# A change to a kernel

A Trainium2 kernel in raw Bass. Each change is traced through the code before it is run; then its result is given, and at the end why.

## The inputs

The reference program's inputs, by name, type and shape:

~~~text
x: float32 [4, 1024, 256]
ctx_1024: float32 [4, 77, 256]
L0_xattn_Wq: float32 [256, 256]
L0_xattn_Wk: float32 [256, 256]
L0_xattn_Wv: float32 [256, 256]
L0_xattn_Wp: float32 [256, 256]
L0_ffn_router_w: float32 [8, 256]
L0_ffn_w1: float32 [8, 256, 1024]
L0_ffn_w2: float32 [8, 1024, 256]
L1_xattn_Wv: float32 [16, 16]
L1_xattn_Wk: float32 [16, 16]
L1_xattn_Wq: float32 [16, 16]
L1_xattn_Wo: float32 [256, 256]
L1_xattn_bo: float32 [256]
L1_ffn_U1: float32 [256, 64]
L1_ffn_V1: float32 [64, 1024]
L1_ffn_b1: float32 [1024]
L1_ffn_U2: float32 [1024, 64]
L1_ffn_V2: float32 [64, 256]
L1_ffn_b2: float32 [256]
~~~

## The kernel

This version passes the check below. Parts that the changes do not touch are left out, as marked.

~~~python
import numpy as np
import concourse.bass as bass
from concourse import mybir
from contextlib import ExitStack
F32 = mybir.dt.float32
F16 = mybir.dt.float16
BF16 = mybir.dt.bfloat16
I32 = mybir.dt.int32
ACT = mybir.ActivationFunctionType
ALU = mybir.AluOpType
AX = mybir.AxisListType
ds = bass.ds
P = 128
B, S, D = 4, 1024, 256
KEYS = 77
HEADS = 16
HD = D // HEADS
NT = B * S // P
TB = S // P
DC = D // P
# ... lines 21 to 24 left out
E, HID = 8, 1024
# ... lines 26 to 29 left out
WSCALE = 64.0
# ... lines 31 to 34 left out
NEG = -1e30
# ... lines 36 to 45 left out
FIRST_CHUNKS, LENT_CHUNKS = 24, 18
def constants():
# ... lines 48 to 65 left out
    late = NEG * (k[None, None, :] > 16 * i[:, None, None] + j[None, :, None])
# ... lines 67 to 80 left out
def flat(i, n):
    return slice(i * n, (i + 1) * n)
def after(eng, sem, value):
    if isinstance(value, int) and value <= 0:
        return
    eng.wait_ge(sem, value)
def apart(eng, sem, value, passed):
    eng.wait_ge(sem, value)
    if not isinstance(value, int):
        eng.sem_inc(passed, 1)
class Place:
    def __init__(self, nc, ctx):
        self.nc, self.ctx = nc, ctx
    def sb(self, name, shape, dt=F32):
        return self.ctx.enter_context(self.nc.sbuf_tensor(name, shape, dt))
    def bank(self, name, dt=F32):
        return self.ctx.enter_context(self.nc.psum_tensor(name, [P, 2048 // (4 if dt == F32 else 2)], dt))
    def sem(self, name):
        return self.ctx.enter_context(self.nc.semaphore(name))
class Lent:
    def __init__(self, G, at):
        self.G, self.at = G, at
    def sb(self, name, shape, dt=F32):
        n = 1
        for d in shape[1:]:
            n *= d
        size = n * (2 if dt == F32 else 1)
        assert self.at + size <= E * 8 * HID, name
        v = self.G["experts"][0:shape[0], self.at:self.at + size]
        self.at += size
        if dt == F32:
            v = v.bitcast(F32)
        names = "abcde"[:len(shape) - 1]
        return v.rearrange(f"p ({' '.join(names)}) -> p {' '.join(names)}", **dict(zip(names, shape[1:])))
def prepare(nc, A, G):
    with ExitStack() as ctx:
        L, Q = Place(nc, ctx), Lent(G, 0)
# ... lines 118 to 127 left out
        k0 = Q.sb("k0", [P, 2, DC, B * KEYS], F16)
        copies = Q.sb("copies", [P, 8, 8, HD], F16)
        upper, lower = Q.sb("upper", [P, 8, P], F16), Q.sb("lower", [P, 8, P], F16)
        rw = Q.sb("rw", [E, D])
        wx = Q.sb("wx", [P, DC, D + E])
# ... lines 133 to 139 stand in the diff
        s_k, s_kc, s_wo, s_copies, s_rows, s_mean = (
            L.sem(f"p_{n}") for n in ("k", "kc", "wo", "copies", "rows", "mean"))
# ... lines 142 to 157 left out
        at = 0
# ... lines 159 to 165 left out
        with nc.Block() as block:
            @block.sync
            def _(sp):
# ... lines 169 to 177 left out
                sp.dma_start(G["wp"][:, :, 0:D], A["L0_xattn_Wp"].rearrange("(c p) n -> p c n", p=P)).then_inc(s_w, 16)
# ... lines 179 to 211 left out
                nc.gpsimd.tensor_copy(G["late"][:, :], first("latekeys")[0:37, :])
# ... lines 213 to 248 left out
                            last = nc.tensor.transpose(ps[:, flat(c, P)], G["wp"][:, i, flat(c, P)], ident)
# ... lines 250 to 342 left out
                        last = nc.vector.tensor_copy(G["wp"][:, i, D:D + E], ps[:, 0:E])
# ... lines 344 to 360 left out
def expert_chunk(A, ch):
# ... lines 362 to 364 left out
    at = e * HID + (kk - DC) * (HID // 2)
# ... lines 366 to 381 left out
def attend_first(nc, A, G):
    GROUPS = NT // 4
    CONVERT = dict(zip([-5, -4, -2, 0, 2, 4, 6, 8, 10, 12, 14, 16, 18, 20, 22, 24, 26, 28], range(LENT_CHUNKS)))
    assert len(CONVERT) == LENT_CHUNKS
    with ExitStack() as ctx:
        L = Place(nc, ctx)
        Q = G["lent"]
# ... lines 389 to 395 stand in the diff
        ve1, rstd1 = L.sb("ve1_0", [P, 2, 1]), G["rstd1"]
        lx = L.sb("lx_0", [P, NT, E])
        qcat = L.sb("qcat_0", [P, 4, HEADS, HR], F16)
        qT = L.sb("qT_0", [P, 2, 8, P], F16)
        rec = L.sb("rec_0", [P, 2, HEADS])
        t_ps, q_ps, v_ps = L.bank("t_ps_0"), L.bank("q_ps_0"), L.bank("v_ps_0")
# ... lines 402 to 404 left out
        sT_ps = ctx.enter_context(nc.psum_tensor("sT_ps_0", [P, 2, 512], F32))
        x_in, w_in = G["x_in"], G["w_in"]
        w2 = x[:, :, :].rearrange("p n d -> p (n d)").rearrange("p (i n) -> p i n", i=2)
        w2_in = [L.sem(f"w2_in{i}_0") for i in range(2)]
# ... lines 409 to 413 left out
        t_bank = lambda n: turned_ps[n % 2] if n in REST else t_ps[:, 0:D]
        p_bank = lambda n: proj_ps[n % 2] if n in REST else q_ps[:, 0:D + E]
        xr_in, stored = ([L.sem(f"{n}{i}_0") for i in range(2)] for n in ("xr_in", "stored"))
        ch, var_ok, rstd_ok, rows_done, xT_ok, q_done, qhi_ok, hi2_ok, qlo_ok, lx_ok, lx_out, lx_in = (
            L.sem(f"{n}_0") for n in ("ch", "var_ok", "rstd_ok", "rows_done", "xT_ok", "q_done", "qhi_ok", "hi2_ok",
                                      "qlo_ok", "lx_ok", "lx_out", "lx_in"))
# ... lines 420 to 428 stand in the diff
        STEPS = range(-5, NT + 1)
        REST = range(NT - 4, NT)
        tile = lambda n: 0 <= n < NT
        upto = lambda n: min(max(n, 0), NT)
        with nc.Block() as block:
            @block.sync
            def _(sp):
# ... lines 436 to 439 left out
                def residual(g, r):
                    after(sp, x1_ok, 4 * (g - 1) + 2 * r + 2)
                    rows = A["x"].rearrange("b (g t j a r) d -> b g r a t j d", g=2, t=32, j=2, a=4, r=2)
                    for a in range(4):
                        sp.dma_start(xr[flat(a, 32), flat(r, 2), :], rows[g // 2, g % 2, r, a, :, :, :]).then_inc(xr_in[r], 16)
# ... lines 445 to 500 left out
            def _(pool):
                def diagonal(f, i):
                    b, heads = f // 8, ds((4 * (f % 4) + 2 * i) * KEYS, 2 * KEYS)
# ... lines 504 to 515 left out
                def deviation(n):
                    pool.wait_ge(var1_ok, n + 1)
                    nc.gpsimd.tensor_scalar(ve1[:, n % 2, :], mv1[:, n % 4, 1:2], EPS, None, ALU.add).then_inc(ve1_ok, 1)
# ... lines 519 to 521 left out
                for k in STEPS:
                    f = k + 3
                    if tile(k + 4):
                        if k == -4:
                            pool.wait_ge(v_ok, 1)
# ... lines 527 to 532 left out
                    if tile(k + 5):
                        n = k + 5
                        pool.wait_ge(var_ok, n + 1)
                        nc.gpsimd.tensor_scalar(ve[:, n % 2, :], mv[:, n % 4, 1:2], EPS, None, ALU.add).then_inc(ve_ok, 1)
# ... lines 537 to 542 left out
            def _(pe):
                mm = nc.tensor.matmul
                def heads_out(n, k):
                    g = n // 4
                    pe.wait_ge(oe_ok, max(4 * g + 4, upto(k - 1)))
# ... lines 548 to 553 left out
                    last.then_inc(o_done, 1)
                def scores_by_key(k, qh):
# ... lines 556 to 559 left out
                    late = g % 2 == 0
                    for q2 in range(2):
                        q = 2 * qh + q2
                        for r in range(2):
                            last = mm(sT_ps[0:KEYS, r, flat(q2, 256)],
                                      G["kcat"][0][flat(r, HR), g // 2, ds((4 * hq + q) * KEYS, KEYS)],
                                      qT[flat(r, HR), k % 2, :, flat(q, 32)], start=q2 == 0, stop=not late and q2 == 1)
                    if late:
                        for r in range(2):
                            last = mm(sT_ps[0:KEYS, r, :].rearrange("p (a t) -> p a t", t=32)[:, :, 0:5],
                                      G["latekey"][:, :], G["queryid"][:, r, :, :], start=False, stop=True)
# ... lines 571 to 577 stand in the diff
                    last.then_inc(qh_done, 1)
                def scores(f, c):
                    if c == 0:
                        pe.wait_ge(qhT_ok, f + 1)
                        pe.wait_ge(bd_ok, 2 * f + 2)
                    after(pe, max_ok, 2 * f + c)
                    late = f // 4 % 2 == 0
                    for q in range(4):
                        for h in range(2):
                            last = mm(s_ps[flat(q, 32), h, 0:CH], qhT[flat(h, 64), f % 2, c, flat(q, 32)],
                                      bd[flat(h, 64), f % 2, q, :, :].rearrange("p j k -> p (j k)"), start=True, stop=not late)
                    if late:
                        for h in range(2):
                            own = slice(32 * h, 32 * h + 5)
                            last = mm(s_ps[:, h, 0:CH], G["early"][own, :], G["late"][own, flat(2 * c + h, CH)],
                                      start=False, stop=True)
                    last.then_inc(s_done, 1)
                def heads_transposed(n, k):
                    pe.wait_ge(o_ok, n + 1)
                    after(pe, xT_ok, upto(k + 6))
# ... lines 598 to 604 stand in the diff
                def values(k):
                    g, hq = k // 4, k % 4
                    pe.wait_ge(exp_ok, 2 * k + 2)
                    after(pe, oe_ok, k)
                    after(pe, o_ok, upto(k - 3))
                    if k == 0:
                        pe.wait_ge(v_ok, 1)
                    for q in range(4):
                        last = mm(v_ps[32 * q:32 * q + VW, :], G["v0"][:, g // 2, 4 * hq + q, :],
# ... lines 614 to 624 stand in the diff
                    pe.wait_ge(qlo_ok, f + 1)
                    pe.wait_ge(hi2_ok, f + 1)
# ... lines 627 to 631 left out
                    last.then_inc(qT_done, 1)
                def rows_transposed(f, k):
# ... lines 634 to 640 stand in the diff
                def queries(f, k):
                    pe.wait_ge(xT_ok, f + 1)
                    after(pe, lx_ok, f)
                    after(pe, lo_ok, upto(k - 6))
# ... lines 645 to 681 left out
            def _(act):
# ... lines 683 to 686 left out
                def high(f):
# ... lines 688 to 692 left out
                    nc.scalar.activation(qhi[:, f % 2, :], q_ps[:, 0:D], ACT.Copy, scale=rstd[:, f % 4, :]).then_inc(qhi_ok, 1)
                def weights(c):
                    if c in LATE:
                        act.wait_ge(w2_in[LATE[c]], 16)
                    else:
                        act.wait_ge(w_in[c % 2], 16 * (c // 2 + (1 if c < LENT_CHUNKS + 4 else 0)))
                    if c == LENT_CHUNKS:
                        act.wait_ge(v_done, NT)
# ... lines 701 to 705 left out
                        act.wait_ge(s_done, 2 * NT)
                    nc.scalar.activation(high_of(G, c), staging(c), ACT.Copy, scale=WSCALE).then_inc(whi_ok, 1)
# ... lines 708 to 714 stand in the diff
                        high(k + 4)
                    if tile(k + 3):
# ... lines 717 to 719 left out
                        nc.scalar.activation(qhT[:, f % 2, :, :], qh_ps.rearrange("p (c t) -> p c t", c=DC), ACT.Copy) \
# ... lines 721 to 723 left out
                    if tile(k + 5):
# ... lines 725 to 727 left out
                        nc.scalar.activation(xT[:, f % 2, :], t_ps[:, 0:D], ACT.Copy).then_inc(xT_ok, 1)
                    if k in CONVERT:
                        weights(CONVERT[k])
                    if tile(k - 1):
                        n = k - 1
                        act.wait_ge(v_done, n + 1)
                        after(act, o_done, 4 * (n // 4 - 1))
                        nc.scalar.activation(oTu[:, n % 8, :], v_ps[:, :], ACT.Copy).then_inc(oe_ok, 1)
# ... lines 736 to 745 left out
                for i, n in enumerate(REST):
                    heads(n)
                    weights(LENT_CHUNKS + i)
                weights(LENT_CHUNKS + 4)
                weights(LENT_CHUNKS + 5)
            @block.vector
# ... lines 752 to 757 stand in the diff
                    after(dve, qT_done, f - 3)
                    nc.vector.scalar_tensor_tensor(qcat[:, f % 4, :, HD:2 * HD],
                                                   q_ps[:, 0:D].rearrange("p (h e) -> p h e", e=HD), rstd[:, f % 4, :],
                                                   hi, ALU.mult, ALU.subtract).then_inc(qlo_ok, 1)
                    nc.vector.tensor_copy(lx[:, f, :], q_ps[:, D:D + E]).then_inc(lx_ok, 1)
                def statistics(row, i, st, m, sem, at, done):
                    nc.vector.bn_stats(st[:, i, :], row).then_inc(sem, 1)
                    dve.wait_ge(sem, at + 1)
# ... lines 766 to 772 left out
                def heads(n):
                    by_head = v_bank(n).rearrange("p (h e) -> p h e", e=32)
                    dve.wait_ge(o_done, n + 1)
                    nc.vector.reciprocal(rec[:, n % 2, :], by_head[:, :, HD]).then_inc(rec_ok, 1)
                    dve.wait_ge(rec_ok, n + 1)
                    after(dve, oT_done, n - 1)
                    nc.vector.tensor_tensor(o[:, n % 2, :].rearrange("p (h e) -> p h e", e=HD), by_head[:, :, 0:HD],
                                            rec[:, n % 2, :, None].broadcast_to([P, HEADS, HD]), ALU.mult).then_inc(o_ok, 1)
                def result(n):
# ... lines 782 to 789 stand in the diff
                def weights(c, part=slice(0, HID)):
                    dve.wait_ge(whi_ok, c + 1)
                    nc.vector.scalar_tensor_tensor(low_of(G, c)[:, part], staging(c)[:, part], WSCALE, high_of(G, c)[:, part],
                                                   ALU.mult, ALU.subtract).then_inc(wlo_ok, 2 * (part.stop - part.start) // HID)
                def normed_result(n):
                    dve.wait_ge(rstd1_ok, n + 1)
                    nc.vector.tensor_scalar(xn[:, n % 4, :], x1[:, n % 4, :], mv1[:, n % 4, 0:1], rstd1[:, n:n + 1],
                                            ALU.subtract, ALU.mult).then_inc(xn_ok, 1)
                for k in STEPS:
# ... lines 799 to 812 left out
                        statistics(x[:, f % 8, :], f % 4, stats, mv, ch, f, var_ok)
                    if k in CONVERT:
# ... lines 815 to 820 stand in the diff
                        weights(CONVERT[k], flat(1, HID // 2))
                heads(NT - 4)
                result(NT - 5)
# ... lines 824 to 830 stand in the diff
                    result_statistics(n)
                    normed_result(n - 1)
                    weights(LENT_CHUNKS + 1 + i)
                normed_result(NT - 1)
                weights(LENT_CHUNKS + 5)
def allocate(nc, ctx):
    L = Place(nc, ctx)
    keys = L.sb("keys", [P, 2, B, HK], F16)
    return {
        "keys": keys, "khi": [keys[:, 0, :, :]] * 2, "kcat": [keys[:, 1, :, :]], "klo1": keys[:, 1, :, :],
        "dve_passed": L.sem("dve_passed"), "pool_passed": L.sem("pool_passed"),
# ... lines 842 to 848 stand in the diff
        "tile_expert": L.sb("tile_expert", [1, ET], I32),
        "mrows16": L.sb("mrows16", [P, 4, KEYS], F16),
    }
def allocate_first(nc, ctx, G):
    L = Place(nc, ctx)
    G["early"], G["late"] = L.sb("early", [37, P], BF16), L.sb("late", [37, HEADS * KEYS], BF16)
# ... lines 855 to 860 stand in the diff
    G["qhi"], G["qhT"] = Q.sb("qhi_0", [P, 2, D], F16), Q.sb("qhT_0", [P, 2, DC, P], F16)
    G["bd"], G["w"] = Q.sb("bd_0", [P, 2, 4, 4, KEYS], F16), Q.sb("w_0", [P, 2, HID])
    G["x_in"], G["w_in"] = [L.sem(f"x_in{i}_0") for i in range(2)], [L.sem(f"w_in{i}_0") for i in range(2)]
def route(nc, A, G):
    Q = NT // 8
    with ExitStack() as ctx:
        L = Place(nc, ctx)
# ... lines 868 to 874 left out
        nb, ends, base, single, rest, last, split, jump = (
            L.sb(f"{n}_r", [P, E]) for n in ("nb", "ends", "base", "single", "rest", "last", "split", "jump"))
# ... lines 877 to 892 left out
        w_in = [L.sem(f"w_in{i}_r") for i in range(WB)]
        whi_ok, wlo_ok = L.sem("whi_ok_r"), L.sem("wlo_ok_r")
        CHUNKS = 4 * E - FIRST_CHUNKS
        rank_ps, tot_ps, tab_ps = L.bank("rank_ps"), L.bank("tot_ps"), L.bank("tab_ps")
        ch, s_shift, s_exp, s_both, s_cnt, s_hot, s_ids, s_tile, s_tab = (
            L.sem(f"{n}_r") for n in ("ch", "shift", "exp", "both", "cnt", "hot", "ids", "tile", "tab"))
        col = lambda n: G["const"][:, CC[n][0]:CC[n][1]]
        with nc.Block() as block:
# ... lines 901 to 907 left out
            def _(act):
                def weights(c):
                    act.wait_ge(w_in[c % WB], 16 * (c // WB + 1))
                    nc.scalar.activation(high_of(G, FIRST_CHUNKS + c), w[:, c % WB, :], ACT.Copy, scale=WSCALE).then_inc(whi_ok, 1)
# ... lines 912 to 1045 left out
def experts(nc, A, G):
    with ExitStack() as ctx:
        L = Place(nc, ctx)
# ... lines 1049 to 1073 left out
        with nc.Block() as block:
# ... lines 1075 to 1109 left out
            def _(pe):
# ... lines 1111 to 1124 left out
                def step(k):
                    more = k + 1 < ET
                    at, W_ = places[k], width(k)
# ... lines 1128 to 1171 left out
            def _(act):
                def rows(k):
                    act.wait_ge(xT_done, k + 1)
                    after(act, up_done, k * QS)
                    nc.scalar.activation(xT[0][:, :, 0:width(k)], xT_ps[:, :].rearrange("p (c t) -> p c t", c=DC)[:, :, 0:width(k)],
                                         ACT.Copy).then_inc(xhi_ok, 1)
                def step(k, more):
                    for q in range(QS):
                        act.wait_ge(up_done, k * QS + q + 1)
                        after(act, hlo_ok, k * QS + q - 1)
                        nc.scalar.activation(h[:, q % 2, 0:2 * width(k)], up_ps[q][:, 0:2 * width(k)], ACT.Gelu,
                                             scale=1 / WSCALE).then_inc(gelu_ok, 1)
# ... lines 1184 to 1187 left out
                    for n in range(width(k) // P):
                        nc.scalar.activation(y[:, n, :], y_ps[n][:, 0:D], ACT.Copy, scale=1 / WSCALE).then_inc(y_ok, 1)
# ... lines 1190 to 1192 left out
            def _(dve):
                def rows(k):
                    dve.wait_ge(xhi_ok, k + 1)
                    nc.vector.tensor_tensor(xT[1][:, :, 0:width(k)], xT_ps[:, :].rearrange("p (c t) -> p c t", c=DC)[:, :, 0:width(k)],
                                            xT[0][:, :, 0:width(k)], ALU.subtract).then_inc(xlo_ok, 1)
                def step(k, more):
                    for q in range(QS):
# ... lines 1200 to 1204 left out
                        nc.vector.tensor_tensor(hh[1][own], h[own], hh[0][own], ALU.subtract).then_inc(hlo_ok, 1)
# ... lines 1206 to 1209 left out
def attend(nc, A, G):
    GROUPS = NT // 4
    with ExitStack() as ctx:
        L = Place(nc, ctx)
# ... lines 1214 to 1223 left out
        mT = L.sb("mT_a", [P, 2, 4 * P], F16)
        prob = L.sb("prob_a", [KEYS, 2, 4, 4 * P])
        oTu = L.sb("oTu_a", [P, 8, 4 * P])
        rec = L.sb("rec_a", [P, 2, HEADS])
        o = L.sb("o_a", [P, 2, D])
        oT = L.sb("oT_a", [P, 2, D])
# ... lines 1230 to 1236 stand in the diff
        y_in = [L.sem(f"y_in{i}_a") for i in range(4)]
        bo_in, xb_ok, xa_ok, x2_ok, ch, var_ok, rstd_ok, shift_ok, xh_ok = (
            L.sem(f"{n}_a") for n in ("bo_in", "xb_ok", "xa_ok", "x2_ok", "ch", "var_ok", "rstd_ok", "shift_ok", "xh_ok"))
        t_done, hi_ok, lo_ok, s_done, max_ok, mc_ok, mT_done, mT_ok = (
            L.sem(f"{n}_a") for n in ("t_done", "hi_ok", "lo_ok", "s_done", "max_ok", "mc_ok", "mT_done", "mT_ok"))
        v_ok, sT_done, exp_ok, v_done, oe_ok, o_done, rec_ok, o_ok, oT_done, oT_ok, pr_done, x3_ok = (
            L.sem(f"{n}_a") for n in ("v_ok", "sT_done", "exp_ok", "v_done", "oe_ok", "o_done", "rec_ok", "o_ok", "oT_done",
# ... lines 1244 to 1248 left out
        REST = range(NT - 4, NT)
        tile = lambda n: 0 <= n < NT
        EARLY = range(5)
        unit = G["f"]
        heads_bank = lambda n: sT_ps[:, n % 4, :] if n in REST else v_ps[:, :]
        turned_bank = lambda n: s_ps[:, 0:D] if n in REST and n % 2 else t_ps
        result_bank = lambda n: v_ps[:, 0:D] if n in REST and n % 2 else pr_ps
        with nc.Block() as block:
            @block.sync
            def _(sp):
                sp.dma_start(bo[:, :], A["L1_xattn_bo"][None, :].broadcast_to([P, D])).then_inc(bo_in, 16)
                for f in range(NT):
# ... lines 1261 to 1263 left out
                    sp.dma_start(x[:, f % 4, :], A["x1"][f * P:(f + 1) * P, :]).then_inc(x_in[f % 4], 16)
                sp.wait_ge(G["ff_in"], 16 * FF_LOADS)
            @block.gpsimd
            def _(pool):
                def gather(f):
                    after(pool, x2_ok, f - 3)
                    b, s = f // TB, f % TB
                    for n, y in enumerate((y1, y2)):
                        pool.indirect_dma_start(
                            out=y[:, f % 4, :], out_offset=None, in_=A["y"],
                            in_offset=bass.IndirectOffsetOnAxis(ap=G["slots_t"][:, s, n, b:b + 1], axis=0)) \
                            .then_inc(y_in[f % 4], 16)
# ... lines 1276 to 1281 stand in the diff
                for f in range(NT):
                    if f + 3 < NT:
                        gather(f + 3)
                    pool.wait_ge(var_ok, f + 1)
                    nc.gpsimd.tensor_tensor(rstd[:, f % 4, :], ve[:, f % 4, :], G["neghalf"][:, :], ALU.pow) \
                        .then_inc(rstd_ok, 1)
# ... lines 1288 to 1296 stand in the diff
            def _(pe):
                mm = nc.tensor.matmul
                def unit_transposed(pair):
                    pe.wait_ge(unit.xh_ok, 2 * pair + 2)
                    pe.wait_ge(o_ok, NT - 3 + pair)
                    for c in range(DC):
                        for i in range(2):
                            last = nc.tensor.transpose(sT_ps[:, pair, flat(2 * c + i, P)], unit.xh[:, 2 * pair + i, flat(c, P)], ident)
                    last.then_inc(unit.t_done, 1)
# ... lines 1306 to 1312 stand in the diff
                        last = nc.tensor.transpose(heads_bank(n)[:, flat(j, P)], oTu[:, (4 * g + j) % 8, flat(n % 4, P)], ident)
                    last.then_inc(o_done, 1)
                def scores(f, i):
                    b = f // TB
                    if i == 0:
                        pe.wait_ge(hi_ok, f + 1)
                    after(pe, max_ok, 4 * f if f in EARLY else 4 * f + i)
                    mm(sT_ps[:, i, 0:CH] if f in EARLY else s_ps[:, 0:CH], xhi[:, f // 4 % 3, i // 2, flat(f % 4, P)],
# ... lines 1321 to 1339 stand in the diff
                            w, v = ((G["khi"][1][rows, b, keys], xhi[rows, slot, c, :]),
                                    (G["khi"][1][rows, b, keys], xlo[rows, slot, c, :]),
                                    (G["klo1"][rows, b, keys], xhi[rows, slot, c, :]),
                                    (mrows[rows, 2 * c + i, :], mT[rows, g % 2, :]))[term]
                            last = mm(sT_ps[0:KEYS, r, :], w, v, start=term == 0, stop=term == 3)
                            if term == 3 and r % 2:
                                last.then_inc(sT_done, 1)
                def values(k):
                    g, c, i = k // 4, k % 4 // 2, k % 2
                    pe.wait_ge(exp_ok, 2 * k + 2)
                    if k == 0:
                        pe.wait_ge(v_ok, 1)
# ... lines 1352 to 1356 left out
                    last.then_inc(v_done, 1)
                def heads_transposed(n):
                    pe.wait_ge(o_ok, n + 1)
                    pe.wait_ge(lo_ok, min(n + 11, NT))
                    if n in REST:
                        pe.wait_ge(max_ok, 4 * NT)
                        pe.wait_ge(oT_ok, max(n - 1, NT - 4))
                    for c in range(DC):
                        last = nc.tensor.transpose(turned_bank(n)[:, flat(c, P)], o[:, n % 2, flat(c, P)], ident)
                    last.then_inc(oT_done, 1)
# ... lines 1367 to 1372 stand in the diff
                def rows_transposed(f):
                    pe.wait_ge(xh_ok, f + 1)
                    after(pe, lo_ok, f)
                    after(pe, oT_ok, min(f - 10, NT))
# ... lines 1377 to 1379 left out
                for k in STEPS:
# ... lines 1381 to 1383 left out
                    if f in EARLY:
                        for i in range(4):
                            scores(f, i)
                    late = tile(f) and f not in EARLY
                    if late:
# ... lines 1389 to 1396 stand in the diff
                        values(k - 1)
                    if late:
                        scores(f, 2)
# ... lines 1400 to 1417 left out
            def _(act):
                def high(f):
                    act.wait_ge(t_done, f + 1)
                    after(act, sT_done, 8 * (f // 4 - 2))
                    nc.scalar.activation(xhi[:, f // 4 % 3, :, flat(f % 4, P)],
                                         t_ps.rearrange("p (c t) -> p c t", c=DC), ACT.Copy).then_inc(hi_ok, 1)
# ... lines 1424 to 1433 left out
                def values_out(k):
                    act.wait_ge(v_done, k + 1)
                    after(act, o_done, 4 * (k // 4 - 1))
                    nc.scalar.activation(oTu[:, k % 8, :], v_ps[:, :], ACT.Copy).then_inc(oe_ok, 1)
                def heads(n):
                    act.wait_ge(oT_done, n + 1)
                    after(act, pr_done, n - 1)
                    nc.scalar.activation(oT[:, n % 2, :], turned_bank(n), ACT.Copy).then_inc(oT_ok, 1)
                def unit_rows_out(pair):
                    act.wait_ge(unit.t_done, pair + 1)
                    nc.scalar.activation(unit.xhT[:, 0, :, flat(pair, 2 * P)], sT_ps[:, pair, :].rearrange("p (c t) -> p c t", c=DC),
                                         ACT.Copy).then_inc(unit.xhT_ok, 1)
# ... lines 1446 to 1472 left out
            def _(dve):
                nc.vector.memset(mcat[:, :, :], 0.0)
                nc.vector.memset(v_ps[:, :], 0.0).then_inc(v_ok, 1)
                def rows(f):
# ... lines 1477 to 1479 left out
                    nc.vector.scalar_tensor_tensor(xa[:, f % 2, :], y1[:, i, :], G["cw_t"][:, s, 0, b:b + 1], x[:, i, :],
                                                   ALU.mult, ALU.add).then_inc(xa_ok, 1)
                    dve.wait_ge(xa_ok, f + 1)
                    nc.vector.scalar_tensor_tensor(X[:, f, :], y2[:, i, :], G["cw_t"][:, s, 1, b:b + 1], xa[:, f % 2, :],
                                                   ALU.mult, ALU.add).then_inc(x2_ok, 1)
# ... lines 1485 to 1489 left out
                    nc.vector.tensor_scalar(ve[:, i, :], mv[:, i, 1:2], EPS, None, ALU.add).then_inc(var_ok, 1)
                def low(f):
                    dve.wait_ge(hi_ok, f + 1)
                    place = (slice(None), f // 4 % 3, slice(None), flat(f % 4, P))
                    nc.vector.tensor_tensor(xlo[place], t_ps.rearrange("p (c t) -> p c t", c=DC), xhi[place],
                                            ALU.subtract).then_inc(lo_ok, 1)
# ... lines 1496 to 1505 left out
                def maxima(g):
                    dve.wait_ge(max_ok, 16 * g + 16)
                    after(dve, mT_done, g)
# ... lines 1509 to 1518 stand in the diff
                                            rec[:, n % 2, :, None].broadcast_to([P, HEADS, HD]), ALU.mult).then_inc(o_ok, 1)
                def result(n):
                    dve.wait_ge(pr_done, n + 1)
                    dve.wait_ge(xb_ok, n + 1)
                    nc.vector.tensor_tensor(X[:, n, :], result_bank(n), X[:, n, :], ALU.add).then_inc(x3_ok, 1)
                def expand():
                    dve.wait_ge(G["ff_in"], 16 * FF_LOADS)
                    nc.vector.tensor_scalar(G["w1h"][:, 0, :], G["w1"][:, :], WSCALE, None, ALU.mult).then_inc(unit.w1h_ok, 1)
                    dve.wait_ge(unit.w1h_ok, 1)
                    nc.vector.scalar_tensor_tensor(G["w1h"][:, 1, :], G["w1"][:, :], WSCALE, G["w1h"][:, 0, :],
                                                   ALU.mult, ALU.subtract).then_inc(unit.w1h_ok, 1)
                for k in STEPS:
                    f, n = k + 5, k - 5
# ... lines 1532 to 1543 stand in the diff
                    if late:
                        maximum(f, 2)
                    if tile(n):
                        result(n)
                    if late:
# ... lines 1549 to 1553 left out
                    if QUARTERS - 3 <= k <= QUARTERS:
                        unit_rows(nc, dve, G, k - QUARTERS + 3)
# ... lines 1556 to 1565 stand in the diff
class First:
    pass
def unit_rows(nc, dve, G, n):
# ... lines 1569 to 1573 left out
    nc.vector.tensor_scalar(f.ve[:, i, :], f.mv[:, i, 1:2], EPS, None, ALU.add).then_inc(f.var_ok, 1)
# ... lines 1575 to 1578 left out
def unit_normed(nc, dve, G, n):
# ... lines 1580 to 1582 left out
    nc.vector.tensor_scalar(f.xh[:, n % 4, :], G["X"][:, n, :], f.mv[:, n % 4, 0:1], f.rstd[:, n % 4, :],
                            ALU.subtract, ALU.mult).then_inc(f.xh_ok, 1)
# ... lines 1585 to 1594 left out
def allocate_last(nc, ctx, G):
    L = Place(nc, ctx)
# ... lines 1597 to 1601 left out
    G["ff_in"] = L.sem("ff_in")
# ... lines 1603 to 1606 left out
    G["f"].ch, G["f"].var_ok, G["f"].rstd_ok, G["f"].xh_ok, G["f"].t_done, G["f"].xhT_ok, G["f"].w1h_ok = (
        L.sem(f"{n}_f") for n in ("ch", "var_ok", "rstd_ok", "xh_ok", "t_done", "xhT_ok", "w1h_ok"))
def feed_forward(nc, A, G):
    UNITS, U, MS = NT // 4, 4 * P, HID // P
    with ExitStack() as ctx:
        L = Place(nc, ctx)
# ... lines 1613 to 1630 left out
        with nc.Block() as block:
# ... lines 1632 to 1641 left out
            def _(pool):
                def biased(n):
                    pool.wait_ge(xh_ok, n + 1)
                    nc.gpsimd.tensor_tensor(X[:, n, :], X[:, n, :], b2[:, :], ALU.add).then_inc(b2_ok, 1)
# ... lines 1646 to 1782 left out
        G = allocate(nc, ctx)
# ... lines 1784 to 1811 left out
~~~

## The check

Each version is built for the chip and then run in the instruction-level simulator with its race detector on. The run must end, and the outputs must be finite and agree with the reference within bounds. A version can fail by a data race, a semaphore race, a deadlock, NaN or inf, wrong values, a read of memory that it has not written, or a refusal by the build. The simulator fills memory that was never written with NaN and refuses most reads of bytes that still belong to an earlier tile.

## Change 1, to the kernel above

~~~diff
--- before.py
+++ after.py
@@ -133,7 +133,7 @@
         mean = Q.sb("mean", [P, P])
         wpT = Q.sb("wpT", [P, DC, D])
         wo1, wo1p = Q.sb("wo1", [P, DC, D]), Q.sb("wo1p", [P, DC, D])
-        assert Q.at <= LENT_CHUNKS * 2 * HID
+        assert Q.at <= (LENT_CHUNKS - 1) * 2 * HID
         bank = ctx.enter_context(nc.psum_tensor("prep_ps", [P, 8, 512], F32))
         s_in, s_const, s_w, s_lw = L.sem("p_in"), L.sem("p_const"), L.sem("p_w"), L.sem("p_lw")
         s_pe, s_act, s_dve, s_v = L.sem("p_pe"), L.sem("p_act"), L.sem("p_dve"), L.sem("p_v")
@@ -389,7 +389,8 @@
         x, w, xT, qhi, qhT, bd, prob = (G[n] for n in ("x", "w", "xT", "qhi", "qhT", "bd", "prob"))
         oTu = Q.sb("oTu_0", [P, 8, 512])
         xr, x1, xn = (at.sb(f"{n}_0", [P, 4, D]) for n, at in (("xr", Q), ("x1", L), ("xn", L)))
-        o, oT = L.sb("o_0", [P, 2, D]), Q.sb("oT_0", [P, 2, D])
+        o, oT = L.sb("o_0", [P, 2, D]), Q.sb("oT_0", [P, 2, 2, D], F16)
+        wps = L.sb("wps_0", [P, 2, DC, D + E], F16)
         stats, mv = L.sb("stats_0", [P, 4, 6]), L.sb("mv_0", [P, 4, 2])
         ve, rstd = L.sb("ve_0", [P, 2, 1]), L.sb("rstd_0", [P, 4, 1])
         stats1, mv1 = L.sb("stats1_0", [P, 4, 6]), L.sb("mv1_0", [P, 4, 2])
@@ -420,9 +421,9 @@
         qh_done, qhT_ok, bd_ok, s_done, max_ok, qT_done, qT_ok, sT_done, exp_ok = (
             L.sem(f"{n}_0") for n in ("qh_done", "qhT_ok", "bd_ok", "s_done", "max_ok", "qT_done", "qT_ok",
                                       "sT_done", "exp_ok"))
-        v_ok, v_done, oe_ok, o_done, rec_ok, o_ok, oT_done, oT_ok, pr_done, x1_ok = (
-            L.sem(f"{n}_0") for n in ("v_ok", "v_done", "oe_ok", "o_done", "rec_ok", "o_ok", "oT_done", "oT_ok", "pr_done",
-                                      "x1_ok"))
+        v_ok, v_done, oe_ok, o_done, rec_ok, o_ok, oT_done, oT_ok, oTlo_ok, wps_ok, pr_done, x1_ok = (
+            L.sem(f"{n}_0") for n in ("v_ok", "v_done", "oe_ok", "o_done", "rec_ok", "o_ok", "oT_done", "oT_ok", "oTlo_ok",
+                                      "wps_ok", "pr_done", "x1_ok"))
         ch1, var1_ok, rstd1_ok, xn_ok, lo_ok, ve_ok, ve1_ok, whi_ok, wlo_ok = (
             L.sem(f"{n}_0") for n in ("ch1", "var1_ok", "rstd1_ok", "xn_ok", "lo_ok", "ve_ok", "ve1_ok", "whi_ok", "wlo_ok"))
         ident = G["const"][:, CC["ident"][0]:CC["ident"][1]]
@@ -571,7 +572,7 @@
                     last.then_inc(sT_done, 1)
                 def high_transposed(f, k):
                     pe.wait_ge(qhi_ok, f + 1)
-                    after(pe, oT_ok, upto(k - 5))
+                    after(pe, oTlo_ok, upto(k - 5))
                     after(pe, xT_ok, upto(k + 5))
                     for c in range(DC):
                         last = nc.tensor.transpose(qh_ps[:, flat(c, P)], qhi[:, f % 2, flat(c, P)], G["ident16"][:, :])
@@ -598,7 +599,7 @@
                     after(pe, qhT_ok, upto(k + 4))
                     if n in REST:
                         pe.wait_ge(max_ok, 2 * NT)
-                        pe.wait_ge(oT_ok, max(n - 1, NT - 4))
+                        pe.wait_ge(oTlo_ok, max(n - 1, NT - 4))
                     for c in range(DC):
                         last = nc.tensor.transpose(t_bank(n)[:, flat(c, P)], o[:, n % 2, flat(c, P)], ident)
                     last.then_inc(oT_done, 1)
@@ -614,11 +615,14 @@
                                   prob[:, k % 2, q // 2, :, flat(q % 2, 256)], start=True, stop=True)
                     last.then_inc(v_done, 1)
                 def projection(n, k):
-                    pe.wait_ge(oT_ok, n + 1)
+                    pe.wait_ge(oTlo_ok, n + 1)
+                    pe.wait_ge(wps_ok, 2)
                     after(pe, lx_ok, upto(k + 5))
                     after(pe, lo_ok, n - 1 if n in REST else n)
-                    for c in range(DC):
-                        last = mm(p_bank(n), oT[:, n % 2, flat(c, P)], G["wp"][:, c, :], start=c == 0, stop=c == DC - 1)
+                    terms = [(c, *t) for c in range(DC) for t in ((0, 0), (0, 1), (1, 0))]
+                    for i, (c, a, w_) in enumerate(terms):
+                        last = mm(p_bank(n), oT[:, n % 2, a, flat(c, P)], wps[:, w_, c, :],
+                                  start=i == 0, stop=i == len(terms) - 1)
                     last.then_inc(pr_done, 1)
                 def all_transposed(f):
                     pe.wait_ge(max_ok, 2 * f + 2)
@@ -634,7 +638,7 @@
                     pe.wait_ge(x_in[f // 4 % 2], 64 * (f // 8 + 1))
                     after(pe, xT_ok, f)
                     after(pe, qhT_ok, upto(k + 4))
-                    after(pe, oT_ok, upto(k - 5))
+                    after(pe, oTlo_ok, upto(k - 5))
                     for c in range(DC):
                         last = nc.tensor.transpose(t_ps[:, flat(c, P)], x[:, f % 8, flat(c, P)], ident)
                     last.then_inc(rows_done, 1)
@@ -708,7 +712,7 @@
                 def heads(n):
                     act.wait_ge(oT_done, n + 1)
                     after(act, pr_done, n - 1)
-                    nc.scalar.activation(oT[:, n % 2, :], t_bank(n), ACT.Copy).then_inc(oT_ok, 1)
+                    nc.scalar.activation(oT[:, n % 2, 0, :], t_bank(n), ACT.Copy).then_inc(oT_ok, 1)
                 act.wait_ge(v_ok, 1)
                 for k in STEPS:
                     if tile(k + 4):
@@ -752,6 +756,13 @@
             def _(dve):
                 nc.vector.memset(qcat[:, :, :, :], 0.0)
                 nc.vector.memset(v_ps[:, :], 0.0).then_inc(v_ok, 1)
+                nc.vector.tensor_scalar(wps[:, 0, :, :], G["wp"][:, :, :], WSCALE, None, ALU.mult).then_inc(wps_ok, 1)
+                dve.wait_ge(wps_ok, 1)
+                nc.vector.scalar_tensor_tensor(wps[:, 1, :, :], G["wp"][:, :, :], WSCALE, wps[:, 0, :, :],
+                                               ALU.mult, ALU.subtract).then_inc(wps_ok, 1)
+                def heads_low(n):
+                    dve.wait_ge(oT_ok, n + 1)
+                    nc.vector.tensor_tensor(oT[:, n % 2, 1, :], t_bank(n), oT[:, n % 2, 0, :], ALU.subtract).then_inc(oTlo_ok, 1)
                 def low(f):
                     hi = qhi[:, f % 2, :].rearrange("p (h e) -> p h e", e=HD)
                     dve.wait_ge(qhi_ok, f + 1)
@@ -782,8 +793,10 @@
                     dve.wait_ge(pr_done, n + 1)
                     dve.wait_ge(xr_in[n // 2 % 2], 64 * (n // 4 + 1))
                     after(dve, stored[n // 2 % 2], 32 * (n // 4))
-                    nc.vector.tensor_tensor(x1[:, n % 4, :], p_bank(n)[:, 0:D], xr[:, n % 4, :], ALU.add).then_inc(x1_ok, 1)
-                    nc.vector.tensor_copy(G["logits"][:, n, :], p_bank(n)[:, D:D + E]).then_inc(lo_ok, 1)
+                    nc.vector.scalar_tensor_tensor(x1[:, n % 4, :], p_bank(n)[:, 0:D], 1 / WSCALE, xr[:, n % 4, :],
+                                                   ALU.mult, ALU.add).then_inc(x1_ok, 1)
+                    nc.vector.tensor_scalar(G["logits"][:, n, :], p_bank(n)[:, D:D + E], 1 / WSCALE, None, ALU.mult) \
+                        .then_inc(lo_ok, 1)
                 def result_statistics(n):
                     dve.wait_ge(x1_ok, n + 1)
                     statistics(x1[:, n % 4, :], n % 4, stats1, mv1, ch1, n, var1_ok)
@@ -815,6 +828,8 @@
                         weights(CONVERT[k], flat(0, HID // 2))
                     if tile(k + 2):
                         maximum(k + 2, 1)
+                    if tile(k - 5):
+                        heads_low(k - 5)
                     if tile(k - 6):
                         normed_result(k - 6)
                     if k in CONVERT:
@@ -824,7 +839,10 @@
                 heads(NT - 3)
                 result_statistics(NT - 5)
                 weights(LENT_CHUNKS)
+                heads_low(NT - 4)
                 for i, n in enumerate(REST):
+                    if n + 1 < NT:
+                        heads_low(n + 1)
                     if n + 2 < NT:
                         heads(n + 2)
                     result(n)
@@ -842,7 +860,7 @@
         "const": L.sb("const", [P, FIRST]), "ident16": L.sb("ident16", [P, P], F16), "tri16": L.sb("tri16", [P, P], F16),
         "ones16": L.sb("ones16", [P, P], F16), "blocks16": L.sb("blocks16", [P, 8], F16),
         "neghalf": L.sb("neghalf", [P, 1]), "rstd1": L.sb("rstd1", [P, NT]), "lx": L.sb("lx", [P, NT, E]),
-        "woT": L.sb("woT", [P, DC, D]), "wp": L.sb("wp", [P, DC, D + E]),
+        "woT": L.sb("woT", [P, DC, D]),
         "v1": L.sb("v1_sb", [KEYS, B, HEADS, VW]), "kc": L.sb("kc", [P, 2, B, DC, KEYS], F16),
         "logits": L.sb("logits", [P, NT, E]), "cw_t": L.sb("cw_t", [P, TB, 2, B]),
         "slots_t": L.sb("slots_t", [P, TB, 2, B], I32), "token": L.sb("token", [P, HALFT], I32),
@@ -855,6 +873,7 @@
     G["blocks4"] = L.sb("blocks4", [P, 4], F16)
     G["latekey"], G["queryid"] = L.sb("latekey", [KEYS, KEYS], BF16), L.sb("queryid", [KEYS, 2, 16, 5], BF16)
     G["wq0"], G["v0"] = L.sb("wq0", [P, DC, D + E]), L.sb("v0_sb", [KEYS, B, HEADS, VW])
+    G["wp"] = Lent(G, (LENT_CHUNKS - 1) * 2 * HID).sb("wp", [P, DC, D + E])
     Q = G["lent"] = Lent(G, LENT_CHUNKS * 2 * HID)
     G["prob"] = Q.sb("prob_0", [KEYS, 2, 2, 2, 512])
     G["x"], G["xT"] = L.sb("x_0", [P, 8, D]), Q.sb("xT_0", [P, 2, D])
@@ -1230,7 +1249,7 @@
         bo = L.sb("bo_a", [P, D])
         early = L.sb("early_a", [P, 1])
         t_bank, pr_bank, v_ps, s_ps = (L.bank(f"{n}_ps_a") for n in ("t", "pr", "v", "s"))
-        mT_ps = v_ps[:, 0:D].bitcast(F16)
+        mT_ps = pr_bank[:, D:2 * D].bitcast(F16)
         t_ps, pr_ps = t_bank[:, 0:D], pr_bank[:, 0:D]
         sT_ps = ctx.enter_context(nc.psum_tensor("sT_ps_a", [P, 4, 512], F32))
         x_in = [L.sem(f"x_in{i}_a") for i in range(4)]
@@ -1276,6 +1295,7 @@
                 def biased(f):
                     pool.wait_ge(xh_ok, f + 1)
                     nc.gpsimd.tensor_tensor(X[:, f, :], X[:, f, :], bo[:, :], ALU.add).then_inc(xb_ok, 1)
+                LAG = 8
                 for f in range(3):
                     gather(f)
                 pool.wait_ge(bo_in, 16)
@@ -1288,9 +1308,10 @@
                     pool.wait_ge(rstd_ok, f + 1)
                     nc.gpsimd.tensor_scalar(shift[:, f % 4, :], mv[:, f % 4, 0:1], rstd[:, f % 4, :], -1.0, ALU.mult, ALU.mult) \
                         .then_inc(shift_ok, 1)
-                    if f > 0:
-                        biased(f - 1)
-                biased(NT - 1)
+                    if f >= LAG:
+                        biased(f - LAG)
+                for f in range(NT - LAG, NT):
+                    biased(f)
                 for n in range(4):
                     unit_deviation(nc, pool, G, n)
             @block.tensor
@@ -1306,7 +1327,6 @@
                 def heads_out(n, k):
                     g = n // 4
                     pe.wait_ge(oe_ok, max(4 * g + 4, min(k - 1, QUARTERS)))
-                    pe.wait_ge(mT_ok, min(k // 4 + 1, GROUPS))
                     if n in REST:
                         pe.wait_ge(exp_ok, 2 * QUARTERS)
                     for j in range(4):
@@ -1321,19 +1341,23 @@
                        G["khi"][1][:, b, ds(4 * i * KEYS, CH)], start=True, stop=True).then_inc(s_done, 1)
                 def maxima_transposed(g):
                     pe.wait_ge(mc_ok, g + 1)
-                    after(pe, oe_ok, 4 * g - 1)
+                    after(pe, mT_ok, g)
+                    after(pe, x3_ok, 4 * g - 5)
                     for t in range(4):
                         last = nc.tensor.transpose(mT_ps[:, flat(t, P)], mcat[:, t, :], G["ident16"][:, :])
                     last.then_inc(mT_done, 1)
                 def scores_by_key(k):
                     g, c, i = k // 4, k % 4 // 2, k % 2
                     b, slot = g // 2, g % 3
-                    pe.wait_ge(mT_ok, g + 1)
                     pe.wait_ge(lo_ok, 4 * g + 4)
                     after(pe, exp_ok, 2 * k)
                     if k == 0:
                         pe.wait_ge(max_ok, 4 * len(EARLY))
                     for term in range(4):
+                        if term == 3:
+                            pe.wait_ge(mT_ok, g + 1)
+                            if tile(k + 5) and k + 5 not in EARLY:
+                                scores(k + 5, 1)
                         for r in range(4):
                             rows, head = slice(32 * r, 32 * r + 32), 8 * c + 2 * r + i
                             keys = ds(head * KEYS, KEYS)
@@ -1367,6 +1391,7 @@
                 def projection(n):
                     pe.wait_ge(oT_ok, n + 1)
                     after(pe, x3_ok, max(n - 1, NT - 4) if n in REST else n)
+                    pe.wait_ge(mT_ok, min((n + 5) // 4 + 1, GROUPS))
                     for c in range(DC):
                         last = mm(result_bank(n), oT[:, n % 2, flat(c, P)], G["woT"][:, c, :], start=c == 0, stop=c == DC - 1)
                     last.then_inc(pr_done, 1)
@@ -1389,8 +1414,6 @@
                         scores(f, 0)
                     if 0 <= k < QUARTERS:
                         scores_by_key(k)
-                    if late:
-                        scores(f, 1)
                     if tile(n):
                         heads_transposed(n)
                     if 0 <= k - 1 < QUARTERS:
@@ -1509,10 +1532,12 @@
                     nc.vector.tensor_scalar(mcat[:, :, :].rearrange("p t (j w) -> p t j w", w=16)[:, :, :, 0:2 * DC:2],
                                             nmax[:, g % 2, :, :, :].rearrange("p t c j -> p t j c"), 1 / MSCALE, None,
                                             ALU.mult).then_inc(mc_ok, 1)
+                def sums(n):
+                    dve.wait_ge(o_done, n + 1)
+                    nc.vector.reciprocal(rec[:, n % 2, :], heads_bank(n).rearrange("p (h e) -> p h e", e=32)[:, :, HD]) \
+                        .then_inc(rec_ok, 1)
                 def heads(n):
                     by_head = heads_bank(n).rearrange("p (h e) -> p h e", e=32)
-                    dve.wait_ge(o_done, n + 1)
-                    nc.vector.reciprocal(rec[:, n % 2, :], by_head[:, :, HD]).then_inc(rec_ok, 1)
                     dve.wait_ge(rec_ok, n + 1)
                     after(dve, oT_done, n - 1)
                     nc.vector.tensor_tensor(o[:, n % 2, :].rearrange("p (h e) -> p h e", e=HD), by_head[:, :, 0:HD],
@@ -1532,12 +1557,15 @@
                     if tile(f):
                         low(f)
                     if tile(n):
-                        heads(n)
+                        sums(n)
                     late = tile(f) and f not in EARLY
                     if f in EARLY:
                         early_maxima(f)
                     if late:
                         maximum(f, 0)
+                    if tile(n):
+                        heads(n)
+                    if late:
                         maximum(f, 1)
                     if tile(f + 2):
                         rows(f + 2)
@@ -1556,10 +1584,12 @@
                     if QUARTERS - 2 <= k <= QUARTERS:
                         unit_normed(nc, dve, G, k - QUARTERS + 2)
                 unit_normed(nc, dve, G, 3)
-                heads(NT - 4)
-                heads(NT - 3)
+                for n in REST[0:2]:
+                    sums(n)
+                    heads(n)
                 for n in REST:
                     if n + 2 < NT:
+                        sums(n + 2)
                         heads(n + 2)
                     result(n)
 FF_LOADS = 8
~~~

### Trace

1. Hunks in order.
 - `prepare`: the assert limit drops from 18 to 17 chunks of 2·HID.
 - `attend_first`: `oT` becomes an F16 pair `[P, 2, 2, D]` in Lent, and `wps` (F16 pair of `wp`, times 64) is new.
 - New semaphores `oTlo_ok` and `wps_ok`. Waits on `oT_ok` in `high_transposed`, `heads_transposed`, `projection` and `rows_transposed` become waits on `oTlo_ok`. `projection` runs six F16 matmuls.
 - ACT writes `oT[.., 0, :]`; DVE gets `wps` set-up and `heads_low`; `result` scales by 1/WSCALE; the DVE loop and tail call `heads_low`.
 - `wp` leaves `allocate` and is placed in `experts` at chunk 17.
 - `attend`: `mT_ps` moves from `v_ps` to the upper half of `pr_bank`; `biased` lags by 8; several `mT_ok`, `oe_ok`, `x3_ok` waits move; `scores(f, 1)` moves into `scores_by_key`; DVE `heads` splits into `sums` and `heads`.

2. Space. `wps` takes 2·2·264·2 = 2112 bytes per partition; `wp` gave back 2·264·4 = 2112. `oT` was 2·256·4 = 2048 bytes and is 2·2·256·2 = 2048. Nothing grows in `attend_first`, and elsewhere 2112 bytes are freed.

3. Where does `wp` lie now? Start 17·2048 = 34816 F16 elements, size 2·264·2 = 1056, end 35872, below the lent start of 36864. Prepare's own scratch is held under 34816 by the changed assert. Printed parts come to about 9200 elements; lines 118 to 127 are left out, so the total cannot be formed. The name `G["wp"]` is filled by prepare's DMA and by `G["wp"][:, i, D:D + E]`, as before.

4. Who overwrites those bytes? Chunks 0 to 17 fill the area below 36864, judging by the lent boundary; `high_of` and `low_of` are left out. Chunk 17 converts at k = 28, chunk 16 at k = 26. Is DVE's read of `wp` ordered before ACT's write? ACT `heads(n)` does `after(act, pr_done, n - 1)`, and `projection` did `pe.wait_ge(wps_ok, 2)`. By k = 26 ACT has passed such waits. The later DVE writes follow on the same queue and behind `whi_ok`.

5. `wps` set-up. The first op raises `wps_ok` to 1, DVE waits for 1, then the second raises it to 2. DVE's read of `wps[:, 0]` is behind a semaphore, which matters because the Trainium skill's VectorE page says program order alone does not make a same-engine read-after-write safe. Only PE waits for 2. No other increment exists.

6. Operands. `heads_low` reads one PSUM input and one SBUF F16 input; `result` reads one PSUM and one SBUF. Both stay within the skill's limit of one PSUM tensor input per VectorE instruction. Matmul operands are F16 on both sides, 264 fp32 columns in one bank. The six terms give hi·hi + hi·lo + lo·hi per c, with `start` on the first and `stop` on the sixth; the missing lo·lo is about 2^-22 relative. The factor 64 is taken out of both `x1` and `logits`.

7. `t_ps` and `oT` reuse. Step k: `heads_transposed(k-5)` writes `t_ps`, ACT copies it, and `heads_low(k-5)` reads it after `oT_ok` ≥ k-4. The next PE writers, in step k+1, wait `oTlo_ok` ≥ k-4. So ACT and DVE reads never meet each other or a PE write in that bank. `oT` slot n%2: ACT waits `pr_done` n-1, so projection n-2 is done, and DVE follows ACT. In REST, tile NT-2 waits `oTlo_ok` ≥ NT-3, which covers tile NT-4 in the same bank.

8. Can `heads_low` deadlock in the loop? `result(k-6)` runs in step k, since the tail's first `result` is `result(NT-5)`; projection(k-6) needs `heads_low(k-6)`, done in step k-1. `heads_low(k-5)` needs ACT `heads(k-5)`, PE `heads_transposed(k-5)` and DVE `heads(k-5)`. The last must stand in the omitted lines 799 to 812, ahead of it. After `heads_low` only `normed_result` and a second weights half remain in DVE's step. Counts: k = 5..32 gives tiles 0..27.

9. Tail. DVE: heads 28, result 27, heads 29, weights 18, low 28; then low 29, heads 30, result 28, weights 19; low 30, heads 31, result 29, weights 20; low 31. ACT: heads 28, weights 18, heads 29, weights 19, heads 30, weights 20, heads 31. `heads_low(29)` needs ACT heads 29, whose `pr_done` 28 (tile 27) is met. `result(28)` needs `oTlo_ok` 29, from low 28. `heads_low(31)` needs ACT weights 20 and `pr_done` 30, both available after iteration i = 1. No cycle appears.

10. `mT_ps` in `pr_bank`. Columns 256 to 511 as F16 give 512, four transposes of 128. Can the readers meet? `maxima_transposed(g)` waits `x3_ok` 4g-5, so tile 4g-6 has been read by DVE. `projection(n)` runs in step n+5; tile 4g-5 waits `mT_ok` g+1, so the copy out of `mT_ps` is done before `pr_ps` is written or read. The bank has one user at a time. The transposes clear bits there, but never between the two projection matmuls.

11. Is the `x3_ok` wait reachable? It needs projection(4g-6), in step 4g-1, to stand ahead of `maxima_transposed(g)`. The call lies in 1381 to 1383 or 1400 to 1417, left out. The old `oe_ok` 4g-1 places it after values(4g-2), also in step 4g-1, and the scores of step 4g need it. A slot after the projection fits; the exact order stays unseen. DVE's `result` precedes only `maximum(f, 3)`, so a wait there can be met.

12. Removed waits. `heads_out`'s `mT_ok` and the transpose's `oe_ok` guarded `v_ps`, which no longer holds `mT`. `mT_ok` g now guards `mT_ps` reuse. In `scores_by_key` only term 3 reads `mT`, and its wait stands there.

13. `scores(k+5, 1)` inside `scores_by_key`: late tiles 5..31 mean k = 0..26, all within 0 ≤ k < QUARTERS, so each runs once. It writes `s_ps`, another bank than the open `sT_ps` groups. It waits `max_ok` 4f+1, from `maximum(f, 0)`, behind only `low` and `sums(n)`. Previously the same point lay behind `heads(n)`, so `heads_out(n)` must already precede it. `maximum(f, 1)` comes after `heads(n)`, whose inputs are earlier.

14. `sums`/`heads`: `rec_ok` n+1 still separates them. `v_ps` is read later than before, yet `heads_transposed(n)` waits `o_ok` n+1 before `values(k-1)` writes it.

15. `LAG`. Pool formerly waited `xh_ok` f in iteration f, which also protected `rstd[:, f % 4]` and `shift`. Now it has waited only for about f-8. Is slot f-4 still being read? Pool waits `var_ok` f+1; DVE `rows(f)` follows `low(f-2)` in its step, which waits `hi_ok` f-1, hence `t_done` and `xh_ok` f-1. So xh(f-2) is finished and the slot is free. `result(k-5)` needs iteration k+3, whose `rows(k+3)` ran at step k-4. No stall cycle.

16. Weighing. No fault is met in the printed lines. The riskiest access is Pool's overwrite of `rstd`, closed by `low`'s `dve.wait_ge(hi_ok, f + 1)` ahead of `rows(f + 2)`; next is the shared `pr_bank`, closed by `pe.wait_ge(mT_ok, min((n + 5) // 4 + 1, GROUPS))` and `after(pe, x3_ok, 4 * g - 5)`. What remains open is the unseen place of `maxima_transposed` and the prepare total. The forecast is a pass.

Verdict before the run: it passes the check (chance of passing: 82 in 100).

### Result

The version passed the check. It also gave the right result on a Trainium2 chip.

## Why change 1 passed

A near version was refused by the build:

~~~text
AssertionError: ran out of SBUF while allocating tensor qT_0 (dt.float16[128, 2, 8, 128]); need 4096B, have 3264B (base=226080, top=229344)
  line 1838, in kernel: program(nc, args)
  line 1818, in program: attend_first(nc, A, G)
  line 400, in attend_first: qT = L.sb("qT_0", [P, 2, 8, P], F16)
  line 95, in sb: return self.ctx.enter_context(self.nc.sbuf_tensor(name, shape, dt))
~~~

From that version to this one:

~~~diff
--- before.py
+++ after.py
@@ -134,5 +134,5 @@
         wpT = Q.sb("wpT", [P, DC, D])
         wo1, wo1p = Q.sb("wo1", [P, DC, D]), Q.sb("wo1p", [P, DC, D])
-        assert Q.at <= LENT_CHUNKS * 2 * HID
+        assert Q.at <= (LENT_CHUNKS - 1) * 2 * HID
         bank = ctx.enter_context(nc.psum_tensor("prep_ps", [P, 8, 512], F32))
         s_in, s_const, s_w, s_lw = L.sem("p_in"), L.sem("p_const"), L.sem("p_w"), L.sem("p_lw")
@@ -861,5 +861,5 @@
         "ones16": L.sb("ones16", [P, P], F16), "blocks16": L.sb("blocks16", [P, 8], F16),
         "neghalf": L.sb("neghalf", [P, 1]), "rstd1": L.sb("rstd1", [P, NT]), "lx": L.sb("lx", [P, NT, E]),
-        "woT": L.sb("woT", [P, DC, D]), "wp": L.sb("wp", [P, DC, D + E]),
+        "woT": L.sb("woT", [P, DC, D]),
         "v1": L.sb("v1_sb", [KEYS, B, HEADS, VW]), "kc": L.sb("kc", [P, 2, B, DC, KEYS], F16),
         "logits": L.sb("logits", [P, NT, E]), "cw_t": L.sb("cw_t", [P, TB, 2, B]),
@@ -874,4 +874,5 @@
     G["latekey"], G["queryid"] = L.sb("latekey", [KEYS, KEYS], BF16), L.sb("queryid", [KEYS, 2, 16, 5], BF16)
     G["wq0"], G["v0"] = L.sb("wq0", [P, DC, D + E]), L.sb("v0_sb", [KEYS, B, HEADS, VW])
+    G["wp"] = Lent(G, (LENT_CHUNKS - 1) * 2 * HID).sb("wp", [P, DC, D + E])
     Q = G["lent"] = Lent(G, LENT_CHUNKS * 2 * HID)
     G["prob"] = Q.sb("prob_0", [KEYS, 2, 2, 2, 512])
~~~

The tightest place is SBUF while `attend_first` allocates. The new `wps` takes 2·2·264·2 = 2112 bytes per partition. The near version added it but still kept `wp`, 2·264·4 = 2112 bytes, in `allocate`. Its message says `qT_0` needs 4096 bytes and 3264 are left, so it is 832 short.

Dropping `wp` from `allocate` gives back 2112: 5376 are left, `qT_0` fits with 1280 over, and `rec_0` takes 128 of those. The rule, that tensors live together must fit the partition, is stated by the message.

The line that keeps it right is `G["wp"] = Lent(G, (LENT_CHUNKS - 1) * 2 * HID).sb("wp", [P, DC, D + E])`. It puts `wp` at F16 elements 34816 to 35872 of `experts`, below the lent area at 36864. `assert Q.at <= (LENT_CHUNKS - 1) * 2 * HID` keeps the scratch of `prepare` off it.

The borrowed bytes are safe to reuse because only the two `wps` set-up operations read `wp` in the printed part of `attend_first`, and `projection` waits `wps_ok` 2. ACT's `heads` waits on `pr_done` long before the last lent chunk converts at k = 28. That this chunk covers those bytes is likely; `high_of` is left out.

The trace in hindsight. The forecast was right. Step 2 decided it: 2112 bytes added by `wps`, 2112 returned by `wp`, so a kernel that fitted still fits; the near version's message confirms how much that return matters. Steps 3 and 4 cover the price of the move, and their numbers hold on recount: 9200 elements printed, 34816, 35872, k = 28.

Step 3's total and step 4's chunk layout rest on left-out lines; so do the place of `maxima_transposed` in step 11 and part of steps 8 and 13. The pass settles the `prepare` total, since the assert held, and that the order in step 11 does not hang. Step 16 ranks the `rstd` overwrite and `pr_bank` as riskiest; no run shows either breaking.

To carry over. When a change adds a converted copy of a weight in SBUF, check whether the original's bytes are given back in the same allocation, and if the original moves into borrowed space, check both the earlier scratch limit and that its last read precedes the first write of the owner.
